# A change to a kernel

A Trainium2 kernel in Tile. Each change is traced through the code before it is run; then its result is given, and at the end why.

## The inputs

From the reference program:

~~~python
kernel_name = 'mk_sandwich_d1_jaxref_r2_a8ec8b'
~~~

The reference program's inputs, by name, type and shape:

~~~text
L0_attn_x: float32 [8, 2048, 512]
L0_attn_Wq: float32 [512, 512]
L0_attn_bq: float32 [512]
L0_attn_Wk: float32 [512, 512]
L0_attn_bk: float32 [512]
L0_attn_Wv: float32 [512, 512]
L0_attn_bv: float32 [512]
L0_attn_Wo: float32 [512, 512]
L0_attn_bo: float32 [512]
L0_ffn_attn_mask: bool [2048, 2048]
L0_ffn_Wg: float32 [512, 16]
L0_ffn_Wq: float32 [16, 512, 64]
L0_ffn_bq: float32 [16, 64]
L0_ffn_Wkv: float32 [16, 512, 128]
L0_ffn_bkv: float32 [16, 128]
L0_ffn_Wo: float32 [16, 64, 512]
L0_ffn_bo: float32 [512]
L0_ffn_ln_g: float32 [512]
L0_ffn_ln_b: float32 [512]
~~~

## The kernel

This version passes the check below.

~~~python
from contextlib import ExitStack
import concourse.bass as bass
import concourse.tile as tile
from concourse import mybir
from concourse._compat import with_exitstack
from concourse.masks import make_identity
F32 = mybir.dt.float32
BF16 = mybir.dt.bfloat16
AF = mybir.ActivationFunctionType
ALU = mybir.AluOpType
AX = mybir.AxisListType
PSUM = bass.MemoryType.PSUM
DRAM = bass.MemoryType.DRAM
EPS = 1e-5
FAR = -(2.0**100)
@with_exitstack
def head_attention_norms(
    ctx: ExitStack,
    tc: tile.TileContext,
    x: bass.AP,
    wqT: bass.AP,
    bq: bass.AP,
    wkT: bass.AP,
    bk: bass.AP,
    wvT: bass.AP,
    bv: bass.AP,
    woT: bass.AP,
    bo: bass.AP,
    ln_g: bass.AP,
    ln_b: bass.AP,
    out: bass.AP,
):
    nc = tc.nc
    NB, S, E = x.shape
    P = 128
    H, D = 16, 32
    assert NB // H == 0, "experts that take tokens"
    EC = E // P
    Q4 = 4
    UT = 512
    UPB = S // UT
    NU = NB * UPB
    SCALE = 1.0 / D**0.5
    const = ctx.enter_context(tc.tile_pool(name="const", bufs=1))
    xpool = ctx.enter_context(tc.tile_pool(name="xpool", bufs=6))
    pool2 = ctx.enter_context(tc.tile_pool(name="pool2", bufs=2))
    pool1 = ctx.enter_context(tc.tile_pool(name="pool1", bufs=1))
    epool = ctx.enter_context(tc.tile_pool(name="epool", bufs=3))
    dpool = ctx.enter_context(tc.tile_pool(name="dpool", bufs=4))
    small = ctx.enter_context(tc.tile_pool(name="small", bufs=8))
    dram = ctx.enter_context(tc.tile_pool(name="dram", bufs=4, space=DRAM))
    ps_sc = ctx.enter_context(tc.tile_pool(name="ps_sc", bufs=2, space=PSUM))
    ps_pj = ctx.enter_context(tc.tile_pool(name="ps_pj", bufs=5, space=PSUM))
    ps_av = ctx.enter_context(tc.tile_pool(name="ps_av", bufs=1, space=PSUM))
    ident = const.tile([P, P], F32, name="ident")
    make_identity(nc, ident)
    nhalf = const.tile([P, 4], F32, name="nhalf")
    nc.vector.memset(nhalf, -0.5)
    sel = const.tile([2, P // 2, 2], BF16, name="sel")
    far = const.tile([2, 2 * P, 2], BF16, name="far")
    eye = ident[0:2, 0:2].unsqueeze(1)
    nc.vector.tensor_copy(sel, eye.to_broadcast([2, P // 2, 2]))
    nc.vector.tensor_scalar(far, eye.to_broadcast([2, 2 * P, 2]), -1.0, -FAR, ALU.add, ALU.mult)
    weights, row_const, head_bias = {}, {}, {}
    def load_weight(name, src, parts=1):
        w = const.tile([P, EC, E], F32, name="w" + name)
        n = E // parts
        for i in range(parts):
            f = slice(n * i, n * i + n)
            nc.sync.dma_start(w[:, :, f], src.rearrange("(ec p) f -> p ec f", p=P)[:, :, f])
        weights[name] = w
    def load_head_bias(name, b):
        t = const.tile([P, Q4], F32, name="b" + name)
        with nc.allow_non_contiguous_dma(reason="head biases, once"):
            nc.gpsimd.dma_start(t, b.rearrange("(a p) -> p a", p=P))
        head_bias[name] = t
    def load_row(name, b):
        t = const.tile([P, E], F32, name="r" + name)
        nc.sync.dma_start(t, b.unsqueeze(0).to_broadcast([P, E]))
        row_const[name] = t
    def centre_output():
        ts = [weights["o"][:, c, :] for c in range(Q4)] + [row_const["o"]]
        for i, t in enumerate(ts):
            mv = moments([t], f"wo{i}")
            nc.vector.tensor_scalar(t, t, mv[:, 0, 0:1], None, ALU.subtract)
    kx = const.tile([P, Q4, H, P], F32, name="kx")
    ex = [const.tile([P, H, Q4, 32], F32, name=f"ex{i}") for i in range(2)]
    def moments(tiles, name):
        n = len(tiles)
        st = small.tile([P, n, 6], F32, tag=f"st{n}", name=f"st_{name}")
        mv = small.tile([P, n, 2], F32, tag=f"mv{n}", name=f"mv_{name}")
        for i, t in enumerate(tiles):
            nc.vector.bn_stats(st[:, i, :], t)
            nc.vector.bn_aggr(mv[:, i, :], st[:, i, :])
        return mv
    def rsqrt(mv, name, mul, add):
        n = mv.shape[1]
        rs = small.tile([P, n], F32, tag=f"rs{n}", name=f"rs_{name}")
        nc.gpsimd.tensor_scalar(rs, mv[:, :, 1], mul, add, ALU.mult, ALU.add)
        nc.gpsimd.tensor_tensor(rs, rs, nhalf[:, :n], ALU.pow)
        return rs
    xs, xT = {}, {}
    def load_x(u, J):
        n, w = divmod(u, UPB)
        t = xpool.tile([P, E], F32, tag="x", name=f"x_{u}_{J}")
        s0 = UT * w + P * J
        src = x[n, s0 : s0 + P, :].rearrange("(i b t) e -> b i t e", b=2, t=16)
        for p in range(2):
            nc.sync.dma_start(t[64 * p : 64 * p + 64], src[p])
        xs[u, J] = t
    def norm_x(u, Js):
        tiles = [xs[u, J] for J in Js]
        mv = moments(tiles, f"x{u}_{Js[0]}")
        rs = rsqrt(mv, f"x{u}_{Js[0]}", 1.0, EPS)
        for a, t in enumerate(tiles):
            nc.vector.tensor_scalar(t, t, mv[:, a, 0:1], rs[:, a : a + 1], ALU.subtract, ALU.mult)
    def turn_x(u, J):
        if J == 0:
            xT[u] = pool2.tile([P, EC, UT], F32, tag="xT", name=f"xT_{u}")
        t = xs.pop((u, J))
        ps = ps_pj.tile([P, EC, P], F32, tag="pj", name=f"px_{u}_{J}")
        for ec in range(EC):
            nc.tensor.transpose(ps[:, ec, :], t[:, ec * P : (ec + 1) * P], ident)
        nc.scalar.copy(xT[u][:, :, P * J : P * J + P], ps)
    qd, vd, scratch = {}, {}, {}
    def project_qk(u, name, a):
        ps = ps_pj.tile([P, UT], F32, tag="pj", name=f"p{name}_{u}_{a}")
        for ec in range(EC):
            nc.tensor.matmul(
                ps, lhsT=weights[name][:, ec, P * a : P * a + P], rhs=xT[u][:, ec, :],
                start=(ec == 0), stop=(ec == EC - 1),
            )
        t = epool.tile([P, Q4, P], F32, tag="qk", name=f"{name}e_{u}_{a}", bufs=5)
        src, dst = ps.rearrange("p (J t) -> p J t", J=Q4), t
        if name == "k":
            src = ps.rearrange("p (J b m) -> p J b m", J=Q4, b=2)
            dst = t.rearrange("p J (m b) -> p J b m", b=2)
        nc.scalar.activation(dst, src, AF.Identity, bias=head_bias[name][:, a : a + 1])
        if a == 0:
            scratch[name] = dram.tile([E, UT], F32, tag=name + "s", name=f"{name}s_{u}", bufs=2)
        nc.sync.dma_start(scratch[name][P * a : P * a + P, :], t.rearrange("p J t -> p (J t)"))
    def spread_qk(u, name):
        src = scratch[name].rearrange("(h d) (J t) -> J d h t", d=D, J=Q4)
        if name == "q":
            qd[u] = pool2.tile([P, H, P], F32, tag="qd", name=f"qd_{u}")
        for J in range(Q4):
            d = slice(32 * J, 32 * J + 32)
            nc.sync.dma_start(qd[u][d] if name == "q" else kx[d, J], src[J])
    def project_v(u, J):
        ps = ps_pj.tile([P, E], F32, tag="pj", name=f"pv_{u}_{J}")
        for ec in range(EC):
            nc.tensor.matmul(
                ps, lhsT=xT[u][:, ec, P * J : P * J + P], rhs=weights["v"][:, ec, :],
                start=(ec == 0), stop=(ec == EC - 1),
            )
        t = epool.tile([P, E], F32, tag="vn", name=f"vn_{u}_{J}", bufs=2)
        nc.vector.tensor_tensor(t, ps, row_const["v"], ALU.add)
        if J == 0:
            scratch["v"] = dram.tile([H, P, Q4, D], F32, tag="vs", name=f"vs_{u}", bufs=2)
        nc.sync.dma_start(
            scratch["v"][:, :, J, :].rearrange("h t d -> t h d"), t.rearrange("p (h d) -> p h d", h=H)
        )
    def spread_v(u):
        src = scratch["v"].rearrange("h (b i m) J d -> i (h b) (m J d)", b=2, i=Q4)
        vd[u] = pool2.tile([P, 16, Q4, D], F32, tag="vd", name=f"vd_{u}")
        for i in range(Q4):
            nc.sync.dma_start(vd[u][32 * i : 32 * i + 32].rearrange("p m J d -> p (m J d)"), src[i])
    oT = {}
    def attend(u, c):
        ps = ps_sc.tile([P, 4, P], F32, tag="sc", name=f"sc_{u}_{c}")
        nc.tensor.matmul(
            ps.rearrange("p g k -> p (g k)"),
            lhsT=sel.rearrange("a h p -> a (h p)"),
            rhs=far.rearrange("a h p -> a (h p)"),
            start=True, stop=False,
        )
        for rh in range(4):
            for i in range(Q4):
                m = 16 * i + 4 * c + rh
                nc.tensor.matmul(
                    ps[32 * i : 32 * i + 32, rh, :],
                    lhsT=qd[u].rearrange("p h (b m) -> p (h b) m", b=2)[:, :, m],
                    rhs=kx[:, :, :, 2 * m : 2 * m + 2],
                    start=False, stop=(rh == 3),
                    tile_position=(0, 32 * i),
                )
        g = ps.rearrange("p r (J k) -> p (r J) k", J=Q4)
        top = small.tile([P, 16], F32, tag="top", name=f"top_{u}_{c}")
        nc.vector.tensor_reduce(top, g, axis=AX.X, op=ALU.max)
        e = epool.tile([P, 16, 32], F32, tag="e", name=f"e_{u}_{c}")
        nc.vector.tensor_tensor(e, g, top.unsqueeze(2).to_broadcast([P, 16, 32]), ALU.subtract)
        nc.scalar.activation(e, e, AF.Exp, scale=SCALE)
        den = small.tile([P, 16], F32, tag="den", name=f"den_{u}_{c}")
        nc.vector.tensor_reduce(den, e, axis=AX.X, op=ALU.add)
        nc.vector.reciprocal(den, den)
        nc.gpsimd.tensor_tensor(e, e, den.unsqueeze(2).to_broadcast([P, 16, 32]), ALU.mult)
        t = epool.tile([P, 16, 32], F32, tag="eT", name=f"eT_{u}_{c}", bufs=2)
        nc.vector.transpose(t.rearrange("p g k -> p (g k)"), e.rearrange("p g k -> p (g k)"))
        for i in range(Q4):
            q = slice(32 * i, 32 * i + 32)
            nc.scalar.copy(ex[c % 2][q, :, i, :], t[q])
    def weigh(u, c):
        ps = ps_av.tile([P, 16, H, 2], F32, tag="av", name=f"av_{u}_{c}")
        for J in range(Q4):
            for rh in range(4):
                nc.tensor.matmul(
                    ps[32 * rh : 32 * rh + 32, 4 * J : 4 * J + 4].rearrange("p i h b -> p (i h b)"),
                    lhsT=vd[u][:, 4 * c + rh, J, :],
                    rhs=ex[c % 2][:, 4 * rh + J].rearrange("p i k -> p (i k)"),
                    start=True, stop=True,
                    tile_position=(0, 32 * rh),
                )
        if c == 0:
            oT[u] = pool2.tile([P, Q4, H, 32], F32, tag="oT", name=f"oT_{u}")
        nc.scalar.copy(
            oT[u][:, c].rearrange("p h (g b) -> p g h b", b=2), ps
        )
    res = {}
    def load_r(u, k):
        n, w = divmod(u, UPB)
        r = dpool.tile([P, E], F32, tag="r", name=f"r_{u}_{k}", bufs=3)
        rows = x[n].rearrange("(h R) e -> h R e", h=H)[4 * k : 4 * k + 4, 32 * w : 32 * w + 32, :]
        nc.gpsimd.dma_start(r, rows)
        res[u, k] = r
    def project_rows(u, k, ps, cs):
        for c in cs:
            nc.tensor.matmul(
                ps,
                lhsT=oT[u][:, c, 4 * k : 4 * k + 4, :].rearrange("p h r -> p (h r)"),
                rhs=weights["o"][:, c, :],
                start=(c == 0), stop=(c == Q4 - 1),
            )
    def bank(u, k):
        return ps_pj.tile([P, E], F32, tag="pj", name=f"pd_{u}_{k}")
    def rows_out(u, k, ps=None):
        n, w = divmod(u, UPB)
        if ps is None:
            ps = bank(u, k)
            project_rows(u, k, ps, range(Q4))
        r = res.pop((u, k))
        a = dpool.tile([P, E], F32, tag="a", name=f"a_{u}_{k}")
        nc.vector.tensor_tensor(a, ps, row_const["o"], ALU.add)
        mv = moments([a], f"d0_{u}_{k}")
        rs = rsqrt(mv, f"d0_{u}_{k}", 1.0, EPS)
        nc.vector.scalar_tensor_tensor(r, a, rs, r, ALU.mult, ALU.add)
        mv = moments([r], f"d1_{u}_{k}")
        rs = rsqrt(mv, f"d1_{u}_{k}", 1.0 + EPS, EPS * EPS)
        nc.vector.scalar_tensor_tensor(a, r, mv[:, 0, 0:1], row_const["g"], ALU.subtract, ALU.mult)
        nc.vector.scalar_tensor_tensor(a, a, rs, row_const["b"], ALU.mult, ALU.add)
        mv = moments([a], f"d2_{u}_{k}")
        rs = rsqrt(mv, f"d2_{u}_{k}", 1.0, EPS)
        nm = small.tile([P, 1], F32, tag="nm", name=f"nm_{u}_{k}")
        nc.vector.scalar_tensor_tensor(nm, mv[:, 0, 0:1], -1.0, rs, ALU.mult, ALU.mult)
        nc.scalar.activation(a, a, AF.Identity, bias=nm, scale=rs)
        nc.gpsimd.tensor_tensor(a, a, r, ALU.add)
        rows = out[n].rearrange("(h R) e -> h R e", h=H)[4 * k : 4 * k + 4, 32 * w : 32 * w + 32, :]
        nc.gpsimd.dma_start(rows, a)
    def order(*names):
        return [(name, i) for name in names for i in range(4)]
    def project(u, item):
        name, i = item
        if name == "v":
            project_v(u, i)
        else:
            project_qk(u, name, i)
    with tc.manual_schedule(engines={mybir.EngineType.PE}):
        for J in range(Q4):
            load_x(0, J)
        load_head_bias("k", bk)
        load_weight("k", wkT, parts=4)
        load_head_bias("q", bq)
        for J in range(Q4):
            norm_x(0, (J,))
            turn_x(0, J)
        nc.vector.memset(kx, 0.0)
        for t in ex:
            nc.gpsimd.memset(t, 0.0)
        load_weight("q", wqT)
        for J in range(2):
            load_x(1, J)
        load_weight("v", wvT)
        load_row("v", bv)
        for J in range(2, 4):
            load_x(1, J)
        for b, item in enumerate(order("k", "q", "v")):
            project(0, item)
            if b == 3:
                spread_qk(0, "k")
                norm_x(1, (0, 1))
            if b == 7:
                spread_qk(0, "q")
                load_weight("o", woT)
                for name, src in (("o", bo), ("g", ln_g), ("b", ln_b)):
                    load_row(name, src)
                norm_x(1, (2, 3))
            if b == 11:
                spread_v(0)
            if b % 2 == 1 and b > 3:
                J = (b - 5) // 2
                turn_x(1, J)
                if J >= 2:
                    load_x(2, J - 2)
        centre_output()
        B = order("q", "k", "v")
        for u in range(NU - 1):
            if u + 2 < NU:
                norm_x(u + 2, (0, 1))
            for c in range(Q4):
                attend(u, c)
                if u >= 1:
                    load_r(u - 1, c)
                if c == 3:
                    spread_qk(u + 1, "k")
                project(u + 1, B[3 * c])
                if c == 1:
                    spread_qk(u + 1, "q")
                project(u + 1, B[3 * c + 1])
                if c > 0:
                    weigh(u, c - 1)
                elif u > 0:
                    weigh(u - 1, 3)
                if u + 2 < NU:
                    if c == 2:
                        norm_x(u + 2, (2, 3))
                    turn_x(u + 2, c)
                    if c < 2:
                        load_x(u + 2, c + 2)
                    elif u + 3 < NU:
                        load_x(u + 3, c - 2)
                project(u + 1, B[3 * c + 2])
                if c == 3:
                    spread_v(u + 1)
                if u >= 1:
                    rows_out(u - 1, c)
        u = NU - 1
        for c in range(Q4):
            load_r(u - 1, c)
        banks = []
        def gather(c):
            weigh(u, c)
            for k in range(Q4):
                if c == 0:
                    banks.append(bank(u, k))
                project_rows(u, k, banks[k], (c,))
        for c in range(Q4):
            attend(u, c)
            if c == 0:
                weigh(u - 1, 3)
            rows_out(u - 1, c)
            if c > 0:
                gather(c - 1)
        for k in range(Q4):
            load_r(u, k)
        gather(3)
        for k in range(Q4):
            rows_out(u, k, banks[k])
_SHAPE = (8, 2048, 512)
def kernel(**inputs):
    import numpy as _np
    import concourse.bacc as _bacc
    import concourse.tile as _tile
    from concourse import mybir as _mybir
    from concourse.bass_utils import run_bass_kernel_spmd as _run
    nc = _bacc.Bacc("TRN2", target_bir_lowering=False, num_devices=1)
    arrays, args = {}, []
    def give(name, a):
        a = _np.ascontiguousarray(a)
        arrays[f"in_{name}_dram"] = a
        args.append(nc.dram_tensor(f"in_{name}_dram", a.shape, _mybir.dt.from_np(a.dtype), kind="ExternalInput").ap())
    give("x", inputs["L0_attn_x"])
    for m in "qkvo":
        give(f"w{m}T", _np.asarray(inputs[f"L0_attn_W{m}"]).T)
        give(f"b{m}", inputs[f"L0_attn_b{m}"])
    give("ln_g", inputs["L0_ffn_ln_g"])
    give("ln_b", inputs["L0_ffn_ln_b"])
    args.append(nc.dram_tensor("out_dram", _SHAPE, _mybir.dt.float32, kind="ExternalOutput").ap())
    with _tile.TileContext(nc) as tc:
        head_attention_norms(tc, *args)
    r = _run(nc, [arrays], core_ids=[0])
    return r.results[0]["out_dram"]
~~~

## The check

Each version is built for the chip and then run in the instruction-level simulator with its race detector on. The run must end, and the outputs must be finite and agree with the reference within bounds. A version can fail by a data race, a semaphore race, a deadlock, NaN or inf, wrong values, a read of memory that it has not written, or a refusal by the build. The simulator fills memory that was never written with NaN and refuses most reads of bytes that still belong to an earlier tile. Tile gives a tile its slot at its first write; tiles of one tag take their slots in the order in which the code first writes them, while other ready work may be reordered; a deadlock over slots is found when the kernel is built.

## Change 1, to the kernel above

~~~diff
--- before.py
+++ after.py
@@ -9,6 +9,7 @@
 AF = mybir.ActivationFunctionType
 ALU = mybir.AluOpType
 AX = mybir.AxisListType
+ET = mybir.EngineType
 PSUM = bass.MemoryType.PSUM
 DRAM = bass.MemoryType.DRAM
 EPS = 1e-5
@@ -40,27 +41,32 @@
     UT = 512
     UPB = S // UT
     NU = NB * UPB
+    NT = Q4 * NU
     SCALE = 1.0 / D**0.5
     const = ctx.enter_context(tc.tile_pool(name="const", bufs=1))
-    xpool = ctx.enter_context(tc.tile_pool(name="xpool", bufs=6))
+    xpool = ctx.enter_context(tc.tile_pool(name="xpool", bufs=5))
     pool2 = ctx.enter_context(tc.tile_pool(name="pool2", bufs=2))
-    pool1 = ctx.enter_context(tc.tile_pool(name="pool1", bufs=1))
-    epool = ctx.enter_context(tc.tile_pool(name="epool", bufs=3))
+    epool = ctx.enter_context(tc.tile_pool(name="epool", bufs=2))
     dpool = ctx.enter_context(tc.tile_pool(name="dpool", bufs=4))
     small = ctx.enter_context(tc.tile_pool(name="small", bufs=8))
-    dram = ctx.enter_context(tc.tile_pool(name="dram", bufs=4, space=DRAM))
+    dram = ctx.enter_context(tc.tile_pool(name="dram", bufs=2, space=DRAM))
     ps_sc = ctx.enter_context(tc.tile_pool(name="ps_sc", bufs=2, space=PSUM))
     ps_pj = ctx.enter_context(tc.tile_pool(name="ps_pj", bufs=5, space=PSUM))
     ps_av = ctx.enter_context(tc.tile_pool(name="ps_av", bufs=1, space=PSUM))
     ident = const.tile([P, P], F32, name="ident")
-    make_identity(nc, ident)
-    nhalf = const.tile([P, 4], F32, name="nhalf")
-    nc.vector.memset(nhalf, -0.5)
-    sel = const.tile([2, P // 2, 2], BF16, name="sel")
-    far = const.tile([2, 2 * P, 2], BF16, name="far")
-    eye = ident[0:2, 0:2].unsqueeze(1)
-    nc.vector.tensor_copy(sel, eye.to_broadcast([2, P // 2, 2]))
-    nc.vector.tensor_scalar(far, eye.to_broadcast([2, 2 * P, 2]), -1.0, -FAR, ALU.add, ALU.mult)
+    nhalf = const.tile([P, 1], F32, name="nhalf")
+    sel = const.tile([P, P // 2, 2], BF16, name="sel")
+    far = const.tile([P, 2 * P, 2], BF16, name="far")
+    kx = const.tile([P, Q4, H, P], F32, name="kx")
+    ex = const.tile([P, H, Q4, 32], F32, name="ex")
+    bo3 = const.tile([P, E], BF16, name="bo3")
+    ones = const.tile([P, P], BF16, name="ones")
+    def make_masks():
+        eye = ident[0:2, 0:2].unsqueeze(1)
+        nc.vector.memset(sel, 0.0)
+        nc.vector.memset(far, 0.0)
+        nc.vector.tensor_copy(sel[0:2], eye.to_broadcast([2, P // 2, 2]))
+        nc.vector.tensor_scalar(far[0:2], eye.to_broadcast([2, 2 * P, 2]), -1.0, -FAR, ALU.add, ALU.mult)
     weights, row_const, head_bias = {}, {}, {}
     def load_weight(name, src, parts=1):
         w = const.tile([P, EC, E], F32, name="w" + name)
@@ -78,50 +84,57 @@
         t = const.tile([P, E], F32, name="r" + name)
         nc.sync.dma_start(t, b.unsqueeze(0).to_broadcast([P, E]))
         row_const[name] = t
+    def moments(t, name):
+        st = small.tile([P, 6], F32, tag="st", name=f"st_{name}")
+        mv = small.tile([P, 2], F32, tag="mv", name=f"mv_{name}")
+        nc.vector.bn_stats(st, t)
+        nc.vector.bn_aggr(mv, st)
+        return mv
+    def rsqrt(v, name, mul, add):
+        rs = small.tile([P, 1], F32, tag="rs", name=f"rs_{name}")
+        nc.gpsimd.tensor_scalar(rs, v, mul, add, ALU.mult, ALU.add)
+        nc.gpsimd.tensor_tensor(rs, rs, nhalf, ALU.pow)
+        return rs
     def centre_output():
-        ts = [weights["o"][:, c, :] for c in range(Q4)] + [row_const["o"]]
-        for i, t in enumerate(ts):
-            mv = moments([t], f"wo{i}")
-            nc.vector.tensor_scalar(t, t, mv[:, 0, 0:1], None, ALU.subtract)
-    kx = const.tile([P, Q4, H, P], F32, name="kx")
-    ex = [const.tile([P, H, Q4, 32], F32, name=f"ex{i}") for i in range(2)]
-    def moments(tiles, name):
-        n = len(tiles)
-        st = small.tile([P, n, 6], F32, tag=f"st{n}", name=f"st_{name}")
-        mv = small.tile([P, n, 2], F32, tag=f"mv{n}", name=f"mv_{name}")
-        for i, t in enumerate(tiles):
-            nc.vector.bn_stats(st[:, i, :], t)
-            nc.vector.bn_aggr(mv[:, i, :], st[:, i, :])
-        return mv
-    def rsqrt(mv, name, mul, add):
-        n = mv.shape[1]
-        rs = small.tile([P, n], F32, tag=f"rs{n}", name=f"rs_{name}")
-        nc.gpsimd.tensor_scalar(rs, mv[:, :, 1], mul, add, ALU.mult, ALU.add)
-        nc.gpsimd.tensor_tensor(rs, rs, nhalf[:, :n], ALU.pow)
-        return rs
-    xs, xT = {}, {}
-    def load_x(u, J):
-        n, w = divmod(u, UPB)
-        t = xpool.tile([P, E], F32, tag="x", name=f"x_{u}_{J}")
-        s0 = UT * w + P * J
-        src = x[n, s0 : s0 + P, :].rearrange("(i b t) e -> b i t e", b=2, t=16)
-        for p in range(2):
-            nc.sync.dma_start(t[64 * p : 64 * p + 64], src[p])
-        xs[u, J] = t
-    def norm_x(u, Js):
-        tiles = [xs[u, J] for J in Js]
-        mv = moments(tiles, f"x{u}_{Js[0]}")
-        rs = rsqrt(mv, f"x{u}_{Js[0]}", 1.0, EPS)
-        for a, t in enumerate(tiles):
-            nc.vector.tensor_scalar(t, t, mv[:, a, 0:1], rs[:, a : a + 1], ALU.subtract, ALU.mult)
-    def turn_x(u, J):
-        if J == 0:
-            xT[u] = pool2.tile([P, EC, UT], F32, tag="xT", name=f"xT_{u}")
-        t = xs.pop((u, J))
-        ps = ps_pj.tile([P, EC, P], F32, tag="pj", name=f"px_{u}_{J}")
-        for ec in range(EC):
-            nc.tensor.transpose(ps[:, ec, :], t[:, ec * P : (ec + 1) * P], ident)
-        nc.scalar.copy(xT[u][:, :, P * J : P * J + P], ps)
+        for i in range(Q4 + 1):
+            t = weights["o"][:, i, :] if i < Q4 else row_const["o"]
+            mv = moments(t, f"wo{i}")
+            nc.vector.tensor_scalar(t, t, mv[:, 0:1], None, ALU.subtract)
+        left = epool.tile([P, E], F32, tag="vn", name="left")
+        part = epool.tile([P, E], BF16, tag="e", name="part")
+        nc.vector.memset(ones, 0.0)
+        nc.vector.memset(ones[0:3], 1.0)
+        nc.vector.memset(bo3, 0.0)
+        nc.vector.tensor_copy(left[0:1], row_const["o"][0:1])
+        for i in range(3):
+            nc.vector.tensor_copy(part[0:1], left[0:1])
+            nc.sync.dma_start(bo3[i : i + 1, :], part[0:1])
+            if i < 2:
+                nc.vector.tensor_tensor(left[0:1], left[0:1], part[0:1], ALU.subtract)
+    xs, xrs, xT = {}, {}, {}
+    def load_x(t):
+        if t < NT:
+            xs[t] = xpool.tile([P, E], F32, tag="x", name=f"x_{t}")
+            n, s = divmod(P * t, S)
+            nc.sync.dma_start(xs[t], x[n, s : s + P, :])
+    def stat_x(t):
+        if t < NT:
+            mv = moments(xs[t], f"x{t}")
+            xrs[t] = mv, rsqrt(mv[:, 1:2], f"x{t}", 1.0, EPS)
+    def norm_x(t):
+        if t < NT:
+            mv, rs = xrs.pop(t)
+            nc.vector.tensor_scalar(xs[t], xs[t], mv[:, 0:1], rs, ALU.subtract, ALU.mult)
+    def turn_x(t):
+        if t < NT:
+            u, J = divmod(t, Q4)
+            if J == 0:
+                xT[u] = pool2.tile([P, EC, UT], F32, tag="xT", name=f"xT_{u}")
+            ps = ps_pj.tile([P, EC, P], F32, tag="pj", name=f"px_{t}")
+            for ec in range(EC):
+                nc.tensor.transpose(ps[:, ec, :], xs[t][:, ec * P : (ec + 1) * P], ident)
+            del xs[t]
+            return lambda: nc.scalar.copy(xT[u][:, :, P * J : P * J + P], ps)
     qd, vd, scratch = {}, {}, {}
     def project_qk(u, name, a):
         ps = ps_pj.tile([P, UT], F32, tag="pj", name=f"p{name}_{u}_{a}")
@@ -130,15 +143,19 @@
                 ps, lhsT=weights[name][:, ec, P * a : P * a + P], rhs=xT[u][:, ec, :],
                 start=(ec == 0), stop=(ec == EC - 1),
             )
-        t = epool.tile([P, Q4, P], F32, tag="qk", name=f"{name}e_{u}_{a}", bufs=5)
-        src, dst = ps.rearrange("p (J t) -> p J t", J=Q4), t
-        if name == "k":
-            src = ps.rearrange("p (J b m) -> p J b m", J=Q4, b=2)
-            dst = t.rearrange("p J (m b) -> p J b m", b=2)
-        nc.scalar.activation(dst, src, AF.Identity, bias=head_bias[name][:, a : a + 1])
-        if a == 0:
-            scratch[name] = dram.tile([E, UT], F32, tag=name + "s", name=f"{name}s_{u}", bufs=2)
-        nc.sync.dma_start(scratch[name][P * a : P * a + P, :], t.rearrange("p J t -> p (J t)"))
+        def evict():
+            t = epool.tile([P, Q4, P], F32, tag="qk", name=f"{name}e_{u}_{a}", bufs=5)
+            src, dst = ps.rearrange("p (J t) -> p J t", J=Q4), t
+            if name == "k":
+                src = ps.rearrange("p (J b m) -> p J b m", J=Q4, b=2)
+                dst = t.rearrange("p J (m b) -> p J b m", b=2)
+            nc.scalar.activation(dst, src, AF.Identity, bias=head_bias[name][:, a : a + 1])
+            def write():
+                if a == 0:
+                    scratch[name] = dram.tile([E, UT], F32, tag=name + "s", name=f"{name}s_{u}")
+                nc.sync.dma_start(scratch[name][P * a : P * a + P, :], t.rearrange("p J t -> p (J t)"))
+            return write
+        return evict
     def spread_qk(u, name):
         src = scratch[name].rearrange("(h d) (J t) -> J d h t", d=D, J=Q4)
         if name == "q":
@@ -153,20 +170,26 @@
                 ps, lhsT=xT[u][:, ec, P * J : P * J + P], rhs=weights["v"][:, ec, :],
                 start=(ec == 0), stop=(ec == EC - 1),
             )
-        t = epool.tile([P, E], F32, tag="vn", name=f"vn_{u}_{J}", bufs=2)
-        nc.vector.tensor_tensor(t, ps, row_const["v"], ALU.add)
-        if J == 0:
-            scratch["v"] = dram.tile([H, P, Q4, D], F32, tag="vs", name=f"vs_{u}", bufs=2)
-        nc.sync.dma_start(
-            scratch["v"][:, :, J, :].rearrange("h t d -> t h d"), t.rearrange("p (h d) -> p h d", h=H)
-        )
+        def evict():
+            t = epool.tile([P, E], F32, tag="vn", name=f"vn_{u}_{J}")
+            nc.vector.tensor_tensor(t, ps, row_const["v"], ALU.add)
+            def write():
+                if J == 0:
+                    scratch["v"] = dram.tile([H, P, Q4, D], F32, tag="vs", name=f"vs_{u}")
+                dst = scratch["v"][:, :, J, :].rearrange("h t d -> t h d")
+                nc.sync.dma_start(dst, t.rearrange("p (h d) -> p h d", h=H))
+            return write
+        return evict
     def spread_v(u):
         src = scratch["v"].rearrange("h (b i m) J d -> i (h b) (m J d)", b=2, i=Q4)
-        vd[u] = pool2.tile([P, 16, Q4, D], F32, tag="vd", name=f"vd_{u}")
+        vd[u] = pool2.tile([P, 16, Q4, D], F32, tag="vd", name=f"vd_{u}", bufs=1)
         for i in range(Q4):
             nc.sync.dma_start(vd[u][32 * i : 32 * i + 32].rearrange("p m J d -> p (m J d)"), src[i])
-    oT = {}
-    def attend(u, c):
+    def project(u, item):
+        name, i = item
+        return project_v(u, i) if name == "v" else project_qk(u, name, i)
+    oT, sm = {}, {}
+    def scores(u, c):
         ps = ps_sc.tile([P, 4, P], F32, tag="sc", name=f"sc_{u}_{c}")
         nc.tensor.matmul(
             ps.rearrange("p g k -> p (g k)"),
@@ -184,176 +207,268 @@
                     start=False, stop=(rh == 3),
                     tile_position=(0, 32 * i),
                 )
-        g = ps.rearrange("p r (J k) -> p (r J) k", J=Q4)
+        sm[c] = ps.rearrange("p r (J k) -> p (r J) k", J=Q4)
+    def soft_exp(u, c):
+        g = sm[c]
         top = small.tile([P, 16], F32, tag="top", name=f"top_{u}_{c}")
         nc.vector.tensor_reduce(top, g, axis=AX.X, op=ALU.max)
         e = epool.tile([P, 16, 32], F32, tag="e", name=f"e_{u}_{c}")
         nc.vector.tensor_tensor(e, g, top.unsqueeze(2).to_broadcast([P, 16, 32]), ALU.subtract)
         nc.scalar.activation(e, e, AF.Exp, scale=SCALE)
+        sm[c] = e
+    def soft_scale(u, c):
+        e = sm[c]
         den = small.tile([P, 16], F32, tag="den", name=f"den_{u}_{c}")
         nc.vector.tensor_reduce(den, e, axis=AX.X, op=ALU.add)
         nc.vector.reciprocal(den, den)
         nc.gpsimd.tensor_tensor(e, e, den.unsqueeze(2).to_broadcast([P, 16, 32]), ALU.mult)
-        t = epool.tile([P, 16, 32], F32, tag="eT", name=f"eT_{u}_{c}", bufs=2)
+    def soft_turn(u, c):
+        e = sm.pop(c)
+        t = epool.tile([P, 16, 32], F32, tag="eT", name=f"eT_{u}_{c}")
         nc.vector.transpose(t.rearrange("p g k -> p (g k)"), e.rearrange("p g k -> p (g k)"))
         for i in range(Q4):
             q = slice(32 * i, 32 * i + 32)
-            nc.scalar.copy(ex[c % 2][q, :, i, :], t[q])
+            nc.scalar.copy(ex[q, :, i, :], t[q])
     def weigh(u, c):
-        ps = ps_av.tile([P, 16, H, 2], F32, tag="av", name=f"av_{u}_{c}")
+        ps = ps_av.tile([P, H, 32], F32, tag="av", name=f"av_{u}_{c}")
         for J in range(Q4):
             for rh in range(4):
+                o = ps[32 * rh : 32 * rh + 32].rearrange("p h (J b i) -> p J i h b", J=Q4, b=2)
                 nc.tensor.matmul(
-                    ps[32 * rh : 32 * rh + 32, 4 * J : 4 * J + 4].rearrange("p i h b -> p (i h b)"),
+                    o[:, J],
                     lhsT=vd[u][:, 4 * c + rh, J, :],
-                    rhs=ex[c % 2][:, 4 * rh + J].rearrange("p i k -> p (i k)"),
+                    rhs=ex[:, 4 * rh + J].rearrange("p i k -> p (i k)"),
                     start=True, stop=True,
                     tile_position=(0, 32 * rh),
                 )
         if c == 0:
-            oT[u] = pool2.tile([P, Q4, H, 32], F32, tag="oT", name=f"oT_{u}")
+            oT[u] = pool2.tile([P, Q4, Q4, 32, Q4], F32, tag="oT", name=f"oT_{u}")
         nc.scalar.copy(
-            oT[u][:, c].rearrange("p h (g b) -> p g h b", b=2), ps
+            oT[u][:, c].rearrange("p k R h -> p k h R"), ps.rearrange("p (k h) R -> p k h R", k=Q4)
         )
-    res = {}
+    res, rows = {}, {}
+    def rows_of(t, u, k):
+        n, w = divmod(u, UPB)
+        return t[n].rearrange("(h R) e -> R h e", h=H)[32 * w : 32 * w + 32, 4 * k : 4 * k + 4, :]
     def load_r(u, k):
-        n, w = divmod(u, UPB)
-        r = dpool.tile([P, E], F32, tag="r", name=f"r_{u}_{k}", bufs=3)
-        rows = x[n].rearrange("(h R) e -> h R e", h=H)[4 * k : 4 * k + 4, 32 * w : 32 * w + 32, :]
-        nc.gpsimd.dma_start(r, rows)
-        res[u, k] = r
-    def project_rows(u, k, ps, cs):
+        res[u, k] = dpool.tile([P, E], F32, tag="r", name=f"r_{u}_{k}")
+        nc.sync.dma_start(res[u, k], rows_of(x, u, k))
+    def bank(u, k):
+        return ps_pj.tile([P, E], F32, tag="pj", name=f"pd_{u}_{k}")
+    def project_rows(u, k, ps, cs, bias=False):
         for c in cs:
             nc.tensor.matmul(
                 ps,
-                lhsT=oT[u][:, c, 4 * k : 4 * k + 4, :].rearrange("p h r -> p (h r)"),
+                lhsT=oT[u][:, c, k].rearrange("p R h -> p (R h)"),
                 rhs=weights["o"][:, c, :],
-                start=(c == 0), stop=(c == Q4 - 1),
+                start=(c == 0), stop=(c == Q4 - 1 and not bias),
             )
-    def bank(u, k):
-        return ps_pj.tile([P, E], F32, tag="pj", name=f"pd_{u}_{k}")
-    def rows_out(u, k, ps=None):
-        n, w = divmod(u, UPB)
-        if ps is None:
-            ps = bank(u, k)
-            project_rows(u, k, ps, range(Q4))
+        if bias:
+            nc.tensor.matmul(ps, lhsT=ones, rhs=bo3, start=False, stop=True)
+    def rows_sum(u, k, ps, bias):
+        a = dpool.tile([P, E], F32, tag="a", name=f"a_{u}_{k}")
+        ss = small.tile([P, 1], F32, tag="ss", name=f"ss_{u}_{k}")
+        if bias:
+            nc.scalar.activation(a, ps, AF.Square, accum_out=ss)
+            y = ps
+        else:
+            nc.vector.tensor_tensor(a, ps, row_const["o"], ALU.add)
+            nc.scalar.activation(ps, a, AF.Square, accum_out=ss)
+            y = a
+        rows[u, k] = a, y, rsqrt(ss, f"d0_{u}_{k}", 1.0 / E, EPS)
+    def rows_add(u, k):
+        a, y, rs = rows[u, k]
+        r = res[u, k]
+        nc.vector.scalar_tensor_tensor(r, y, rs, r, ALU.mult, ALU.add)
+        mv = moments(r, f"d1_{u}_{k}")
+        rows[u, k] = a, mv, rsqrt(mv[:, 1:2], f"d1_{u}_{k}", 1.0 + EPS, EPS * EPS)
+    def rows_gain(u, k):
+        a, mv, _ = rows[u, k]
+        nc.vector.scalar_tensor_tensor(a, res[u, k], mv[:, 0:1], row_const["g"], ALU.subtract, ALU.mult)
+    def rows_shift(u, k):
+        a, _, rs = rows[u, k]
+        nc.vector.scalar_tensor_tensor(a, a, rs, row_const["b"], ALU.mult, ALU.add)
+    def rows_stat(u, k):
+        a = rows[u, k][0]
+        mv = moments(a, f"d2_{u}_{k}")
+        rows[u, k] = a, mv, rsqrt(mv[:, 1:2], f"d2_{u}_{k}", 1.0, EPS)
+    def rows_end(u, k):
+        a, mv, rs = rows.pop((u, k))
         r = res.pop((u, k))
-        a = dpool.tile([P, E], F32, tag="a", name=f"a_{u}_{k}")
-        nc.vector.tensor_tensor(a, ps, row_const["o"], ALU.add)
-        mv = moments([a], f"d0_{u}_{k}")
-        rs = rsqrt(mv, f"d0_{u}_{k}", 1.0, EPS)
-        nc.vector.scalar_tensor_tensor(r, a, rs, r, ALU.mult, ALU.add)
-        mv = moments([r], f"d1_{u}_{k}")
-        rs = rsqrt(mv, f"d1_{u}_{k}", 1.0 + EPS, EPS * EPS)
-        nc.vector.scalar_tensor_tensor(a, r, mv[:, 0, 0:1], row_const["g"], ALU.subtract, ALU.mult)
-        nc.vector.scalar_tensor_tensor(a, a, rs, row_const["b"], ALU.mult, ALU.add)
-        mv = moments([a], f"d2_{u}_{k}")
-        rs = rsqrt(mv, f"d2_{u}_{k}", 1.0, EPS)
         nm = small.tile([P, 1], F32, tag="nm", name=f"nm_{u}_{k}")
-        nc.vector.scalar_tensor_tensor(nm, mv[:, 0, 0:1], -1.0, rs, ALU.mult, ALU.mult)
+        nc.vector.scalar_tensor_tensor(nm, mv[:, 0:1], -1.0, rs, ALU.mult, ALU.mult)
         nc.scalar.activation(a, a, AF.Identity, bias=nm, scale=rs)
         nc.gpsimd.tensor_tensor(a, a, r, ALU.add)
-        rows = out[n].rearrange("(h R) e -> h R e", h=H)[4 * k : 4 * k + 4, 32 * w : 32 * w + 32, :]
-        nc.gpsimd.dma_start(rows, a)
+        return lambda: nc.sync.dma_start(rows_of(out, u, k), a)
     def order(*names):
         return [(name, i) for name in names for i in range(4)]
-    def project(u, item):
-        name, i = item
-        if name == "v":
-            project_v(u, i)
-        else:
-            project_qk(u, name, i)
-    with tc.manual_schedule(engines={mybir.EngineType.PE}):
-        for J in range(Q4):
-            load_x(0, J)
+    B = order("q", "k", "v")
+    def do(f, *args):
+        if f is not None:
+            return f(*args)
+    def first_unit():
+        make_identity(nc, ident)
+        nc.vector.memset(nhalf, -0.5)
+        for t in range(4):
+            load_x(t)
         load_head_bias("k", bk)
+        load_head_bias("q", bq)
         load_weight("k", wkT, parts=4)
-        load_head_bias("q", bq)
-        for J in range(Q4):
-            norm_x(0, (J,))
-            turn_x(0, J)
-        nc.vector.memset(kx, 0.0)
-        for t in ex:
-            nc.gpsimd.memset(t, 0.0)
+        for t in range(4):
+            stat_x(t)
+            norm_x(t)
+            do(turn_x(t))
         load_weight("q", wqT)
-        for J in range(2):
-            load_x(1, J)
+        load_x(4)
         load_weight("v", wvT)
         load_row("v", bv)
-        for J in range(2, 4):
-            load_x(1, J)
+        make_masks()
+        for J in range(Q4):
+            nc.vector.memset(kx[:, J], 0.0)
+        nc.gpsimd.memset(ex, 0.0)
+        load_x(5)
+        load_x(6)
+        write = None
         for b, item in enumerate(order("k", "q", "v")):
-            project(0, item)
-            if b == 3:
-                spread_qk(0, "k")
-                norm_x(1, (0, 1))
-            if b == 7:
-                spread_qk(0, "q")
+            evict = project(0, item)
+            do(write)
+            write = evict()
+            if b == 1:
                 load_weight("o", woT)
+            if b == 2:
                 for name, src in (("o", bo), ("g", ln_g), ("b", ln_b)):
                     load_row(name, src)
-                norm_x(1, (2, 3))
-            if b == 11:
-                spread_v(0)
-            if b % 2 == 1 and b > 3:
-                J = (b - 5) // 2
-                turn_x(1, J)
-                if J >= 2:
-                    load_x(2, J - 2)
+            if b == 4:
+                spread_qk(0, "k")
+            if b == 8:
+                spread_qk(0, "q")
+            if b in (5, 7, 9, 11):
+                t = 4 + (b - 5) // 2
+                stat_x(t)
+                norm_x(t)
+                do(turn_x(t))
+                load_x(t + 3)
+        write()
         centre_output()
-        B = order("q", "k", "v")
-        for u in range(NU - 1):
-            if u + 2 < NU:
-                norm_x(u + 2, (0, 1))
-            for c in range(Q4):
-                attend(u, c)
-                if u >= 1:
-                    load_r(u - 1, c)
-                if c == 3:
-                    spread_qk(u + 1, "k")
-                project(u + 1, B[3 * c])
-                if c == 1:
-                    spread_qk(u + 1, "q")
-                project(u + 1, B[3 * c + 1])
-                if c > 0:
-                    weigh(u, c - 1)
-                elif u > 0:
-                    weigh(u - 1, 3)
-                if u + 2 < NU:
-                    if c == 2:
-                        norm_x(u + 2, (2, 3))
-                    turn_x(u + 2, c)
-                    if c < 2:
-                        load_x(u + 2, c + 2)
-                    elif u + 3 < NU:
-                        load_x(u + 3, c - 2)
-                project(u + 1, B[3 * c + 2])
-                if c == 3:
-                    spread_v(u + 1)
-                if u >= 1:
-                    rows_out(u - 1, c)
-        u = NU - 1
+        load_x(11)
+        stat_x(8)
+        norm_x(8)
+    def step(u, c):
+        s = Q4 * u + c
+        d = (u - 1, c - 1) if c else (u - 2, 3)
+        if d[0] < 0:
+            d = None
+        scores(u, c)
+        if u >= 1:
+            load_r(u - 1, c)
+        load_x(s + 12)
+        if c == 0:
+            spread_v(u)
+        if d:
+            rows_sum(*d, *pending.pop(), False)
+        soft_exp(u, c)
+        ea = project(u + 1, B[3 * c])
+        if d:
+            rows_add(*d)
+        soft_scale(u, c)
+        if d:
+            rows_gain(*d)
+        wa = ea()
+        soft_turn(u, c)
+        eb = project(u + 1, B[3 * c + 1])
+        wa()
+        if c == 3:
+            spread_qk(u + 1, "k")
+        if d:
+            rows_shift(*d)
+            rows_stat(*d)
+        wb = eb()
+        ex_ = turn_x(s + 8)
+        do(ex_)
+        stat_x(s + 9)
+        ec = project(u + 1, B[3 * c + 2])
+        wb()
+        store = rows_end(*d) if d else None
+        norm_x(s + 9)
+        wc = ec()
+        weigh(u, c)
+        wc()
+        if c == 1:
+            spread_qk(u + 1, "q")
+        do(store)
+        if u >= 1:
+            ps = bank(u - 1, c)
+            project_rows(u - 1, c, ps, range(Q4))
+            pending.append((ps,))
+    def last_unit(u):
+        spread_v(u)
+        for k in range(Q4):
+            load_r(u - 1, k)
+        scores(u, 0)
+        ds = [(u - 2, 3)] + [(u - 1, k) for k in range(Q4)]
+        banks = {}
+        def gather(c, ks):
+            for k in ks:
+                if c == 0:
+                    banks[k] = bank(u, k)
+                project_rows(u, k, banks[k], (c,), bias=(c == Q4 - 1))
+        rows_sum(*ds[0], *pending.pop(), False)
+        store = None
         for c in range(Q4):
-            load_r(u - 1, c)
-        banks = []
-        def gather(c):
-            weigh(u, c)
-            for k in range(Q4):
-                if c == 0:
-                    banks.append(bank(u, k))
-                project_rows(u, k, banks[k], (c,))
-        for c in range(Q4):
-            attend(u, c)
-            if c == 0:
-                weigh(u - 1, 3)
-            rows_out(u - 1, c)
-            if c > 0:
-                gather(c - 1)
+            d, nxt = ds[c], ds[c + 1]
+            soft_exp(u, c)
+            if c < Q4 - 1:
+                scores(u, c + 1)
+            if c:
+                store = rows_end(*ds[c - 1])
+            rows_add(*d)
+            ps = bank(*nxt)
+            project_rows(*nxt, ps, range(Q4), bias=True)
+            rows_sum(*nxt, ps, True)
+            soft_scale(u, c)
+            if c:
+                store()
+                load_r(u, c - 1)
+            rows_gain(*d)
+            rows_shift(*d)
+            if c:
+                weigh(u, c - 1)
+                gather(c - 1, (0, 1, 2))
+            soft_turn(u, c)
+            rows_stat(*d)
+        rows_add(*ds[4])
+        store = rows_end(*ds[3])
+        gather(0, (3,))
+        gather(1, (3,))
+        gather(2, (3,))
+        weigh(u, 3)
+        store()
+        load_r(u, 3)
+        rows_gain(*ds[4])
+        rows_shift(*ds[4])
+        rows_stat(*ds[4])
+        gather(3, range(Q4))
         for k in range(Q4):
-            load_r(u, k)
-        gather(3)
-        for k in range(Q4):
-            rows_out(u, k, banks[k])
+            if k == 3:
+                store = rows_end(*ds[4])
+            rows_sum(u, k, banks[k], True)
+        for k in range(Q4 + 2):
+            if k < Q4:
+                rows_add(u, k)
+            do(store)
+            store = rows_end(u, k - 2) if k >= 2 else None
+            if k < Q4:
+                rows_gain(u, k)
+            if 1 <= k <= Q4:
+                rows_shift(u, k - 1)
+                rows_stat(u, k - 1)
+        store()
+    pending = []
+    with tc.manual_schedule():
+        first_unit()
+        for s in range(NT - Q4):
+            step(*divmod(s, Q4))
+        last_unit(NU - 1)
 _SHAPE = (8, 2048, 512)
 def kernel(**inputs):
     import numpy as _np
~~~

### Trace

**Step 1. The diff, in order.**
- `NT = Q4 * NU` = 128. `xpool` 6→5, `epool` 3→2, `dram` 4→2, `pool1` gone.
- `sel`, `far`: 2→128 partitions. `ex`: two buffers→one. New `bo3`, `ones` (bf16). `nhalf` becomes [P,1].
- `moments`/`rsqrt` handle one tile. `centre_output` also fills `bo3`.
- `load_x` takes tokens in natural order. `stat_x`, `norm_x`, `turn_x` go by tile index t.
- `project_*` return `evict`, which returns `write`. `vd` has `bufs=1`.
- `attend` is split into `scores`, `soft_exp`, `soft_scale`, `soft_turn`. `weigh` writes a strided bank. `oT` is [P,4,4,32,4].
- `rows_out` is split into six parts, with variance from `Square` and `accum_out`. Tag `r` has 4 slots; its DMAs move to sync.
- New `first_unit`, `step`, `last_unit` under `tc.manual_schedule()` for every engine.

**Step 2. Does natural token order still reach the right output row?**
Column 64b+m of block J is now token 128J+64b+m, with m=16i+t. Attention runs over heads inside a token, and the two b values are masked apart, so any pairing is valid. Row R within the unit is token//16 = 8J+4b+i. `"p h (J b i) -> p J i h b"` with b=2, i=4 gives exactly that. The matmul streams `ex[:, 4*rh+J]` as (i, h, b), 4·16·2 = 128, the order of `o[:, J]`. `spread_v` uses position 64b+16i+m and agrees. Order holds.

**Step 3. Rows of `oT`.**
The copy maps `p k R h -> p k h R` against `p (k h) R`. `lhsT` is then (R h), and `rows_of` gives `R h e` over 32×4 = 128 rows, for both x and out.

**Step 4. Is the strided PSUM output legal?**
It has three free dims, fp32, in one bank, with partition start 32rh. Each matmul has `start=True` and disjoint columns. As the Trainium skill's PSUM page states, a first matmul clears written bits and not data, so finished columns survive. The copy reads 16·32 columns, all written by J=0..3. Non-contiguous output only costs time.

**Step 5. Masks.**
`sel` and `far` are zeroed over 128 partitions, then rows 0:2 are filled. Rows 2..127 add 0·0, so K=128 yields the same -2^100 mask. No NaN enters.

**Step 6. `bo3`.**
`left` is the centred bias row, and `part` its bf16 rounding. Three DMAs put the parts in rows 0..2, after `memset(bo3, 0.0)`. `ones[0:3]` is 1 and the rest 0. Three 8-bit pieces recover about 24 bits. Rewriting `part` after its DMA read is a tracked dependency. Only row 0 of `left` and `part` is written, and only row 0 is read.

**Step 7. Variance.**
`woT` and `bo` are centred over E, so y has zero mean, and ss/E+EPS is the old variance plus EPS. In the bias-free branch `a` = ps + bo, and Square dumps back into `ps` in fp32, which ScalarE may write. In the bias branch y is `ps`: one PSUM input beside SBUF `r`. GpSimd reads only `ss`, in SBUF.

**Step 8. Scratch before spread.**
First unit: at b=4 `do(write)` has written k3, and `spread_qk(0,"k")` follows. At b=8 q3 is written. The final `write()` precedes `spread_v(0)` in step(0,0). Middle step: q3 is `ea` of c=1, written by `wa()`; the q spread ends c=1. k3 is `eb` of c=2, and the k spread is in c=3, after `scores(u,3)` has read `kx`. v3 is written in c=3, and the spread comes in the next step.

**Step 9. x slots, five.**
After `first_unit`, x_8..x_11 live. Step 0 loads x_12, filling five, then turns x_8. Step 1 loads x_13 into the freed slot. Tile 9 is normalised in step 0 and turned in step 1. s=116 turns tile 124, s=119 tile 127; afterwards the guards return None, which `do` accepts.

**Step 10. Other single or double buffers.**
`ex` is written by `soft_turn(u,c)`, read by `weigh(u,c)`, then rewritten in the next step. In `last_unit`, `weigh(u,c-1)` precedes `soft_turn(u,c)`. `vd[u]` is first written after `weigh(u-1,3)`. `oT[u]` replaces `oT[u-2]`, last read in step (u-1,3). `xT[u+2]` replaces `xT[u]`, whose last projection is in step (u-1,3).

**Step 11. PSUM.**
2+5+1 = 8 banks. A step takes five `pj` tiles: ea, eb, px, ec, pd; each predecessor has been consumed. Last unit: b0, b1, b2 plus one or two pd. Before b3, `rows_add(*ds[4])` releases the last pd, so slots are free. They are out of rotation, but the passing tail also needed free slots out of rotation: its four held banks leave one for later rows.

**Step 12. Tag `r` in `last_unit`: does it deadlock?**
r(u-2,3) lives when four loads follow, five for four slots. `load_r(u-1,3)` waits for `rows_end(u-2,3)` at c=1, which is later in the code. Before that come `soft_exp`, `scores`, `rows_add(ds[0])`, `project_rows`: none needs a sync DMA behind the blocked one, and `spread_v(u)` was issued ahead. `load_r(u,0)` at c=1 waits for `rows_end(ds[1])` at c=2; (u,1) for c=3; (u,2) for after the loop. Each sits behind the store of the earlier row, so `a` slots drain. `load_r(u,3)` waits for `rows_end(*ds[4])` at k=3. Only a(u,0..2) and a(u-1,3) are needed by then: four slots.

**Step 13. a(u,3).**
Its Square needs the slot of a(u-1,3), whose store is emitted in the next loop. That store needs the GpSimd add, whose ScalarE input precedes this Square in order. On sync it follows only `load_r(u,3)`, freed by the same add. There is no cycle when each engine keeps its own order. The `engines=` argument in the earlier code indicates such per-engine order, but its definition is not printed.

**Step 14. Remaining rows and space.**
`pending` holds one bank, pushed in (u,c) and popped in the next step or in `last_unit`. The final loop ends and stores k=0..3. SBUF totals about 190 KiB, below 208.

**Step 15. Weighing.**
No wrong index, unwritten read or cycle was found. The riskiest accesses are the five `r` loads over four slots. They are closed by `rows_end(*ds[c - 1])`, which needs no later sync DMA. What remains open is how the builder treats a blocked sync queue. The forecast is a pass.

Verdict before the run: it passes the check (chance of passing: 78 in 100).

### Result

The version passed the check. It also gave the right result on a Trainium2 chip.

## Why change 1 passed

A near version deadlocked:

~~~text
DeadlockException: Deadlock detected!
Tile r_31_3_16898 (needed by I-16899, InstDMACopy from kernel.py::255) is waiting for a slot of tag 'r' of pool 'dpool' (bufs=4); all of that tag's slots are held by r_30_3_16518, r_31_0_16659, r_31_1_16753, r_31_2_16825.
Tile a_31_3_16935 (needed by I-16937, InstActivation from kernel.py::272) is waiting for a slot of tag 'a' of pool 'dpool' (bufs=4); all of that tag's slots are held by a_30_3_16814, a_31_0_16917, a_31_1_16923, a_31_2_16929.
If the tiles on a line above must be live at the same time, raise bufs= for their tag or give some of them another tag.
  line 491, in kernel: with _tile.TileContext(nc) as tc:
~~~

From that version to this one:

~~~diff
--- before.py
+++ after.py
@@ -450,6 +450,7 @@
         gather(3, range(Q4))
         for k in range(Q4):
+            if k == 3:
+                store = rows_end(*ds[4])
             rows_sum(u, k, banks[k], True)
-        store = rows_end(*ds[4])
         for k in range(Q4 + 2):
             if k < Q4:
~~~

The tightest place is the tail of `last_unit`, where unit 31's rows take `a` slots while row (30,3) is unfinished. Tag `a` has four slots. Before `rows_sum(u, 3, ...)` they hold a_30_3, a_31_0, a_31_1 and a_31_2, so the `Square` that first writes a_31_3 must wait for a_30_3. That slot is released after its store, which needs the GpSimd add in `rows_end`, which needs the ScalarE `Identity` activation in the same function.

The passing version emits `store = rows_end(*ds[4])` under `if k == 3:`, before that `Square`. The activation is therefore ahead of the waiting one on ScalarE.

The near version emitted it after the loop. The `Square`, named in the message as I-16937 InstActivation, then waited for a_30_3, while the activation that leads to its release stood behind it on ScalarE. The message's holders, a_30_3 and a_31_0 to a_31_2, match. Its `r` line follows from the same block: r_30_3 is freed only by the add in that `rows_end`. `load_r(u, 3)` stands before `rows_end(*ds[4])` in both versions, so that wait alone is harmless.

The deciding rule comes from the code and the message: under `tc.manual_schedule()` each engine keeps code order, and a slot wait blocks what follows on that engine. That the call fixes this order is likely from the message; its definition is not printed.

The trace in hindsight. The forecast was right. Step 13 decided it: the `Square` needs the slot of a(u-1,3), whose store needs the GpSimd add, "whose ScalarE input precedes this Square in order". It did not quote `if k == 3:`, the line that makes this so, and step 15 ranked the earlier `r` loads as riskiest, whereas the near version failed at a_31_3. The recount gives four `a` holders, eight PSUM banks, five live x tiles after the load in step 0, and about 189 KiB of SBUF. Step 13 inferred per-engine order from an argument whose definition is not printed; the deadlock of the near version supports it. The pass settles the doubts about `pj` slots freed out of rotation (step 11) and the blocked sync queue (steps 12 and 15).

To carry over. When a manually ordered kernel defers the last stages of a row, check at each first write that must wait for a slot that every instruction of the waiting engine on which the slot's release depends is emitted ahead of that write. Do this by hand for the tail, where the code order differs from the steady loop.
